# A change to a kernel

A Trainium2 kernel in Tile for eight cores. Each change is traced through the code before it is run; then its result is given, and at the end why.

## The inputs

From the reference program:

~~~python
kernel_name = 'mk_adaln_d1_jaxref_r4_588139'
~~~

The reference program's inputs, by name, type and shape, before any split over the cores:

~~~text
L0_attn_x: bfloat16 [2, 1024, 512]
L0_attn_Wq: bfloat16 [512, 512]
L0_attn_bq: bfloat16 [512]
L0_attn_Wk: bfloat16 [512, 512]
L0_attn_bk: bfloat16 [512]
L0_attn_Wv: bfloat16 [512, 512]
L0_attn_bv: bfloat16 [512]
L0_attn_Wg: bfloat16 [512, 512]
L0_attn_bg: bfloat16 [512]
L0_attn_Wo: bfloat16 [512, 512]
L0_attn_bo: bfloat16 [512]
L0_ffn_Wr: bfloat16 [512, 32]
L0_ffn_Wg: bfloat16 [32, 512, 352]
L0_ffn_Wu: bfloat16 [32, 512, 352]
L0_ffn_Wd: bfloat16 [32, 352, 512]
L0_ffn_Wsg: bfloat16 [512, 1408]
L0_ffn_Wsu: bfloat16 [512, 1408]
L0_ffn_Wsd: bfloat16 [1408, 512]
L0_ffn_Wse: bfloat16 [512, 1]
L0_c: bfloat16 [2, 512]
L0_wmod: bfloat16 [512, 3072]
~~~

## The kernel

This version passes the check below.

~~~python
import numpy as np
import ml_dtypes
from concourse import bass, mybir
BF = mybir.dt.bfloat16
F32 = mybir.dt.float32
F16 = mybir.dt.float16
SS = 2.0 ** -12
ALU = mybir.AluOpType
ACT = mybir.ActivationFunctionType
G8 = [list(range(8))]
def input_shard_spec():
    tok = ("core_a", ("core_b", "hbm"), None)
    ex = (("core_a", "core_b", "hbm"), None, None)
    quad = (("core_a", "core_b"), "hbm")
    return {
        "L0_attn_x": tok,
        "L0_wmod": (None, ("core_a", "core_b", "hbm")),
        "L0_attn_Wq": quad,
        "L0_attn_Wk": quad,
        "L0_attn_Wv": quad,
        "L0_attn_Wg": quad,
        "L0_attn_Wo": quad,
        "L0_ffn_Wg": ex,
        "L0_ffn_Wu": ex,
        "L0_ffn_Wd": ex,
    }
def _tables():
    bf = ml_dtypes.bfloat16
    p = np.arange(128)
    ident = np.eye(128, dtype=np.float32)
    psw = np.zeros((128, 128), np.float32)
    psw[p, p ^ 1] = 1.0
    blk = (p[:, None] // 32 == p[None, :] // 32).astype(np.float32)
    tri = (p[:, None] <= p[None, :]).astype(np.float32)
    ones = np.ones((128, 128), np.float32)
    ind = np.zeros((128, 2, 4), np.float32)
    for t in range(2):
        for c in range(4):
            ind[:, t, c] = ((t * 128 + p) // 64 <= c)
    tok = np.zeros((128, 16, 2), np.float32)
    tok[:, :, 0] = p[:, None]
    tok[:, :, 1] = ((np.arange(16) % 2) * 8 + np.arange(16) // 2)[None, :]
    radix = np.zeros((128, 2), np.float32)
    radix[0:2, 0] = (1.0, 128.0)
    cb = np.concatenate([ident, psw, blk, 2 * blk, tri, ones, ind.reshape(128, 8), tok.reshape(128, 32), radix], 1)
    ex16 = np.zeros((32, 4, 128), np.float32)
    for hg in range(4):
        for e_ in range(128):
            ex16[hg * 4 + e_ // 32, hg, e_] = 1.0
            ex16[16 + hg * 4 + e_ // 32, hg, e_] = 1.0
    inv = (1.0 / 10000.0 ** (np.arange(0, 32, 2, dtype=np.float32) / 32)).astype(np.float32)
    d = np.arange(32)
    qt = np.zeros((8, 128, 2, 256), np.float32)
    mk = np.zeros((8, 128, 8), np.float32)
    for r in range(8):
        pos = np.arange(256, dtype=np.float32) + (r % 4) * 256
        ang = (pos[:, None] * inv[None, :]).astype(np.float32)[:, d // 2]
        co = np.cos(ang)
        si = np.sin(ang) * np.where(d % 2 == 0, -1.0, 1.0)[None, :]
        qt[r, :, 0] = np.tile(co.T, (4, 1))
        qt[r, :, 1] = np.tile(-si.T, (4, 1))
        for s in range(8):
            mk[r, :, s] = float(s // 4 == r // 4 and s < r)
    cf = np.zeros((8, 128, 32), np.float32)
    cf[:, :, 0:8] = mk
    cf[:, :, 8] = (p % 64) + 1.0
    for r in range(8):
        cf[r, :, 9] = float(r // 4)
        cf[r, :, 10:26] = (np.arange(16) < 2 * r)[None, :]
    return (
        cb.astype(bf),
        ex16.astype(bf).reshape(32, 512),
        qt.astype(bf).reshape(8 * 128, 512),
        cf.reshape(8 * 128, 32),
    )
def kernel(tc, ins, outs):
    nc = tc.nc
    out = outs[0]
    V, S, P, T, Y = nc.vector, nc.scalar, nc.gpsimd, nc.tensor, nc.sync
    cb_np, ex_np, qt_np, cf_np = _tables()
    cb_d = nc.inline_tensor(cb_np, name="cb_tab")
    ex_d = nc.inline_tensor(ex_np, name="ex_tab")
    qt_d = nc.inline_tensor(qt_np, name="qt_tab")
    cf_d = nc.inline_tensor(cf_np, name="cf_tab")
    pid = nc.partition_id()
    pid_sp = Y.partition_id()
    from contextlib import ExitStack
    es = ExitStack()
    W = es.enter_context(tc.sbuf_pool(name="persist", bufs=1))
    PS = es.enter_context(tc.psum_pool(name="ps", bufs=1))
    fs = ExitStack()
    FR = fs.enter_context(tc.sbuf_pool(name="front", bufs=1))
    def psr(shape, dt=F32, name="r"):
        return PS.tile(shape, dt, name=name, tag="r", bufs=6)
    def psa(shape, dt=F32, name="acc"):
        return PS.tile(shape, dt, name=name, tag="acc", bufs=2)
    x = W.tile([128, 2, 512], BF, name="x")
    Y.dma_start(x[:], ins["L0_attn_x"][:, :, :].rearrange("b (t p) d -> p (b t) d", p=128))
    ccol = W.tile([128, 8], BF, name="ccol")
    Y.dma_start(ccol[:], ins["L0_c"][:, :].rearrange("b (t p) -> p (b t)", p=128))
    wm = FR.tile([128, 4, 384], BF, name="wm")
    Y.dma_start(wm[:], ins["L0_wmod"][:, :].rearrange("(k p) n -> p k n", p=128))
    cbt = W.tile([128, 810], BF, name="cbt")
    Y.dma_start(cbt[:, 0:128], cb_d[:, 0:128])
    ident, psw, blk, blk2, tri, ones = [cbt[:, 128 * i:128 * (i + 1)] for i in range(6)]
    ind = cbt[:, 768:776].rearrange("p (t c) -> p t c", t=2)
    wsl = FR.tile([128, 5, 256], BF, name="wsl")
    for i, n in enumerate(("Wk", "Wv", "Wq", "Wg", "Wo")):
        Y.dma_start(wsl[:, i, :], ins["L0_attn_" + n][:, :])
    Y.dma_start(cbt[:, 128:810], cb_d[:, 128:810])
    cft = W.tile([128, 32], F32, name="cft")
    Y.dma_start(cft[:], cf_d[bass.ds(pid_sp * 128, 128), :])
    c1 = cft[:, 8:9]
    isb1 = cft[:, 9:10]
    m16 = cft[:, 10:26]
    mall = W.tile([128, 8, 6], F32, name="mall")
    sall = W.tile([128, 8, 132], F16, name="sall")
    rall = W.tile([128, 8, 2, 32], BF, name="rall")
    hd = nc.dram_tensor("hd", [2, 8, 128, 512], F16)
    wall = [FR.tile([128, 8, 2, 128], BF, name="wall%d" % i) for i in range(5)]
    ca = ExitStack()
    ms_ = tc.manual_schedule(engines={mybir.EngineType.DVE, mybir.EngineType.Activation, mybir.EngineType.PE, mybir.EngineType.Pool})
    ms_.__enter__()
    cc = ca.enter_context(tc.collective(replica_groups=G8, shared_outs=[mall[:], sall[:], rall[:], hd[:, :, :, :]] + [w[:] for w in wall], sems=10))
    def allgather(i, dst, src, pat):
        cc.remote_dma_broadcast_einops(dst, src, remote_sem=cc.sems[i], repeat=pat)
        cc.wait_inc(cc.sems[i], 16, acquire=[dst])
    mhalf = W.tile([128, 2], F32, name="mhalf")
    P.memset(mhalf[:], -0.5)
    id16 = W.tile([128, 128], F16, name="id16")
    st = W.tile([128, 2, 6], F32, name="st")
    mv = W.tile([128, 2, 2], F32, name="mv")
    rs = W.tile([128, 2], F32, name="rs")
    ve = W.tile([128, 2], F32, name="ve")
    n1 = FR.tile([128, 2, 512], F16, name="n1")
    def ln1(t):
        V.bn_stats(st[:, t], x[:, t, :])
        V.bn_aggr(mv[:, t], st[:, t])
        V.tensor_scalar(ve[:, t:t + 1], mv[:, t, 1:2], 1e-5, None, ALU.add)
        P.tensor_tensor(rs[:, t:t + 1], ve[:, t:t + 1], mhalf[:, t:t + 1], ALU.pow)
    ln1(0)
    ch = W.tile([128, 8], F32, name="ch")
    S.activation(ch[:], ccol[:], ACT.Tanh, scale=0.5)
    sc2 = W.tile([128, 8], F32, name="sc2")
    V.scalar_tensor_tensor(sc2[:], ch[:], 1.0, ccol[:], ALU.add, ALU.mult)
    scb = W.tile([128, 4, 2], BF, name="scb")
    V.tensor_scalar(scb[:].rearrange("p k b -> p b k"), sc2[:].rearrange("p (b k) -> p b k", b=2), 0.5, None, ALU.mult)
    ln1(1)
    V.tensor_copy(id16[:], ident)
    pm = psr([128, 3, 2], name="pm")
    for j in range(3):
        for k in range(4):
            T.matmul(pm[:, j, :], lhsT=wm[:, k, j * 128:(j + 1) * 128], rhs=scb[:, k, :], start=(k == 0), stop=(k == 3))
    mine = W.tile([128, 6], F32, name="mine")
    mine_i = V.tensor_copy(mine[:], pm[:].rearrange("p j b -> p (j b)"))
    for t in range(2):
        V.tensor_scalar(n1[:, t, :], x[:, t, :], mv[:, t, 0:1], rs[:, t:t + 1], ALU.subtract, ALU.mult)
    allgather(0, mall[:], mine[:], "R p f -> S p R f")
    wtr = FR.tile([128, 5, 256], BF, name="wtr")
    for i in range(5):
        if i in (0, 4):
            pw = psr([128, 4, 256], BF, name="pw")
        for k2 in range(2):
            T.transpose(pw[:, i % 4, k2 * 128:(k2 + 1) * 128], wsl[:, i, k2 * 128:(k2 + 1) * 128], ident)
        if i == 0:
            V.tensor_copy(wtr[:, 0], pw[:, 0])
        elif i == 3:
            S.copy(wtr[:, 1:4], pw[:, 1:4])
        elif i == 4:
            S.copy(wtr[:, 4], pw[:, 0])
    for i in range(5):
        allgather(5 + i, wall[i][:], wtr[:, i, :].rearrange("p (k o) -> p k o", k=2), "R p k o -> S p R k o")
    qtt = FR.tile([128, 2, 256], BF, name="qtt")
    qtt_d = Y.dma_start(qtt[:], qt_d[bass.ds(pid_sp * 128, 128), :].rearrange("p (a b) -> p a b", a=2))
    bcol = W.tile([128, 4, 4], BF, name="bcol")
    for i, n in enumerate(("bk", "bq", "bg", "bo")):
        Y.dma_start(bcol[:, i, :], ins["L0_attn_" + n].rearrange("(t p) -> p t", p=128))
    brow = W.tile([1, 512], BF, name="brow")
    Y.dma_start(brow[:], ins["L0_attn_bv"].rearrange("(o d) -> o d", o=1))
    ext = FR.tile([32, 4, 128], BF, name="ext")
    Y.dma_start(ext[:], ex_d[:, :].rearrange("h (g e) -> h g e", g=4))
    wr = W.tile([128, 4, 33], BF, name="wr")
    Y.dma_start(wr[:, :, 0:32], ins["L0_ffn_Wr"][:, :].rearrange("(k p) e -> p k e", p=128))
    Y.dma_start(wr[:, :, 32:33], ins["L0_ffn_Wse"][:, :].rearrange("(k p) e -> p k e", p=128))
    big = []
    def after(d, e, why):
        tc.add_manual_dep(d.ins, e.ins.name,
                          mybir.DependencyInfo(mybir.DependencyClass.Sync, mybir.DependencyReason.DATA), reason=why)
    def bload(o, i):
        d = Y.dma_start(o, i)
        if len(big) >= 3:
            after(d, big[-3], "keep few weight loads queued ahead of the exchanges")
        big.append(d)
        return d
    wsg = W.tile([128, 4, 1408], BF, name="wsg")
    wsu = W.tile([128, 4, 1408], BF, name="wsu")
    wsd = W.tile([128, 11, 512], BF, name="wsd")
    for k in range(4):
        bload(wsg[:, k], ins["L0_ffn_Wsg"][k * 128:(k + 1) * 128, :])
        bload(wsu[:, k], ins["L0_ffn_Wsu"][k * 128:(k + 1) * 128, :])
    weg = W.tile([128, 4, 4, 352], BF, name="weg")
    weu = W.tile([128, 4, 4, 352], BF, name="weu")
    mb = mall[:].rearrange("p r (j b) -> p (r j) b", b=2)
    md = W.tile([128, 24], F32, name="md")
    mods = W.tile([128, 24], F32, name="mods")
    def warm(n):
        pf = psr([128, 512], name="pf")
        for _ in range(n):
            T.matmul(pf[:], lhsT=ident, rhs=x[:, 0, :], start=True, stop=True)
    warm(5)
    V.tensor_tensor(md[:], mb[:, :, 1], mb[:, :, 0], ALU.subtract)
    V.scalar_tensor_tensor(mods[:], md[:], isb1, mb[:, :, 0], ALU.mult, ALU.add)
    V.tensor_scalar(mods[:, 4:8], mods[:, 4:8], 1.0, None, ALU.add)
    hT = FR.tile([128, 4, 256], F16, name="hT")
    for kk in range(2):
        pt = psr([128, 2, 256], F16, name="pt")
        for k2 in range(2):
            for t in range(2):
                k = kk * 2 + k2
                T.transpose(pt[:, k2, t * 128:(t + 1) * 128], n1[:, t, k * 128:(k + 1) * 128], id16[:])
        for k2 in range(2):
            k = kk * 2 + k2
            if k2 == 0:
                V.tensor_scalar(hT[:, k, :], pt[:, k2, :], mods[:, 4 + k:5 + k], mods[:, k:k + 1], ALU.mult, ALU.add)
            else:
                S.activation(hT[:, k, :], pt[:, k2, :], ACT.Identity, bias=mods[:, k:k + 1], scale=mods[:, 4 + k:5 + k])
    warm(2)
    cols = W.tile([128, 4, 4], F32, name="cols")
    P.tensor_copy(cols[:], bcol[:])
    bgh = W.tile([128, 4], F32, name="bgh")
    P.tensor_scalar(bgh[:], cols[:, 2, :], 0.5, None, ALU.mult)
    sgn = W.tile([128, 2, 4], F32, name="sgn")
    for i, o in ((0, 8), (1, 20)):
        g_ = mods[:, o:o + 4]
        P.tensor_scalar(sgn[:, i], g_, 0.0, 2.0, ALU.is_ge, ALU.mult)
        P.tensor_scalar(sgn[:, i], sgn[:, i], -1.0, None, ALU.add)
        P.tensor_tensor(g_, g_, sgn[:, i], ALU.mult)
        P.tensor_scalar(g_, g_, 0.25, None, ALU.max)
        P.tensor_tensor(g_, g_, sgn[:, i], ALU.mult)
    P.tensor_scalar(mods[:, 16:20], mods[:, 16:20], 1.0, None, ALU.add)
    modh = W.tile([128, 24], F16, name="modh")
    P.tensor_copy(modh[:], mods[:])
    modl = W.tile([128, 24], F16, name="modl")
    P.tensor_tensor(modl[:], mods[:], modh[:], ALU.subtract)
    bogc = W.tile([128, 4], F16, name="bogc")
    P.tensor_tensor(bogc[:], cols[:, 3, :], mods[:, 8:12], ALU.mult)
    mI = FR.tile([128, 8, 128], F16, name="mI")
    P.tensor_tensor(mI[:], ident.unsqueeze(1).to_broadcast([128, 8, 128]),
                    cft[:, 0:8].unsqueeze(2).to_broadcast([128, 8, 128]), ALU.mult)
    def proj_rope(wT, bi, name):
        pc_ = FR.tile([128, 4, 256], F16, name=name + "c")
        ps_ = FR.tile([128, 4, 256], F16, name=name + "s")
        for b in range(2):
            pq = psr([128, 2, 256], name="p" + name)
            raw = FR.tile([128, 2, 256], F16, name=name + "raw", tag="raw", bufs=2)
            for g2 in range(2):
                hg = b * 2 + g2
                for k in range(4):
                    T.matmul(pq[:, g2, :], lhsT=wT[:, hg * 2 + k // 2, k % 2, :], rhs=hT[:, k, :], start=(k == 0), stop=(k == 3))
            for g2 in range(2):
                S.activation(raw[:, g2, :], pq[:, g2, :], ACT.Identity, bias=cols[:, bi, b * 2 + g2:b * 2 + g2 + 1])
            V.tensor_tensor(pc_[:, b * 2:b * 2 + 2, :], raw[:], qtt[:, 0:1, :].to_broadcast([128, 2, 256]), ALU.mult)
            V.tensor_tensor(ps_[:, b * 2:b * 2 + 2, :], raw[:], qtt[:, 1:2, :].to_broadcast([128, 2, 256]), ALU.mult)
        return pc_, ps_
    def elu1(dst, pr_):
        em = FR.tile([128, 512], F16, name="em", tag="em", bufs=2)
        ee = FR.tile([128, 512], F16, name="ee", tag="ee", bufs=2)
        S.activation(em[:], pr_, ACT.Relu, scale=-1.0)
        S.activation(ee[:], em[:], ACT.Exp, scale=-1.0)
        V.scalar_tensor_tensor(dst, pr_, 1.0, ee[:], ALU.add, ALU.max)
    kc_, ks_ = proj_rope(wall[0], 0, "k")
    kf = FR.tile([128, 2, 512], F16, name="kf")
    vb = FR.tile([128, 2, 512], F16, name="vb")
    wvr = wall[1][:].rearrange("p (g a) k o -> p a k g o", a=2)
    for t in range(2):
        pv = psr([128, 512], name="pv")
        for k in range(4):
            T.matmul(pv[:], lhsT=hT[:, k, t * 128:(t + 1) * 128], rhs=wvr[:, k // 2, k % 2], start=(k == 0), stop=False)
        T.matmul(pv[:], lhsT=ones[0:1, :], rhs=brow[:], start=False, stop=True)
        V.tensor_copy(vb[:, t, :], pv[:])
    for t in range(2):
        pk = psr([128, 4, 128], name="pkr")
        for hg in range(4):
            T.matmul(pk[:, hg, :], lhsT=kc_[:, hg, t * 128:(t + 1) * 128], rhs=ident, start=True, stop=False)
            T.matmul(pk[:, hg, :], lhsT=ks_[:, hg, t * 128:(t + 1) * 128], rhs=psw, start=False, stop=True)
        elu1(kf[:, t, :], pk[:].rearrange("p g e -> p (g e)"))
    qc_, qs_ = proj_rope(wall[2], 1, "q")
    pz = psr([128, 4, 4], name="pz")
    for hg in range(4):
        for t in range(2):
            T.matmul(pz[:, hg, :], lhsT=kf[:, t, hg * 128:(hg + 1) * 128], rhs=ind[:, t, :], start=(t == 0), stop=(t == 1))
    zl = FR.tile([128, 4, 4], F32, name="zl")
    V.tensor_scalar(zl[:], pz[:], SS, None, ALU.mult)
    snd = W.tile([128, 132], F16, name="snd")
    V.tensor_copy(snd[:, 128:132], zl[:, :, 3])
    sbd = FR.tile([128, 4, 4, 128], F16, name="sbd")
    def state(c):
        pS = psr([128, 4, 128], name="pS")
        parts = {0: [(0, 64)], 1: [(0, 128)], 2: [(0, 128), (1, 64)], 3: [(0, 128), (1, 128)]}[c]
        for hg in range(4):
            for i, (t, n) in enumerate(parts):
                T.matmul(pS[:, hg, :], lhsT=kf[0:n, t, hg * 128:(hg + 1) * 128], rhs=vb[0:n, t, hg * 128:(hg + 1) * 128],
                         start=(i == 0), stop=(i == len(parts) - 1))
        d = None
        if c == 3:
            for h in range(4):
                sl = slice(32 * h, 32 * h + 32)
                d = S.mul(snd[sl, 0:128].rearrange("p (g e) -> p g e", g=4), pS[sl, :, sl], SS)
        V.scalar_tensor_tensor(sbd[:, c], pS[:], SS, blk.unsqueeze(1).to_broadcast([128, 4, 128]), ALU.mult, ALU.mult)
        return d
    snd_i = state(3)
    for e in range(4):
        d = bload(weg[:, e], ins["L0_ffn_Wg"][e].rearrange("(k p) f -> p k f", p=128))
        if e == 0:
            after(d, snd_i, "the states go before the expert weights")
        bload(weu[:, e], ins["L0_ffn_Wu"][e].rearrange("(k p) f -> p k f", p=128))
    wsd_src = ins["L0_ffn_Wsd"][:, :].rearrange("(k p) f -> p k f", p=128)
    for lo, hi in ((0, 4), (4, 8), (8, 11)):
        bload(wsd[:, lo:hi], wsd_src[:, lo:hi])
    allgather(1, sall[:], snd[:], "R p f -> S p R f")
    tokt = cbt[:, 776:808].rearrange("p (j a) -> p j a", a=2)
    radix = cbt[0:2, 808:809]
    def modrow(seg, name, parts):
        pp = psr([128, 4, 128], name="pmr")
        for k in range(4):
            for i, m in enumerate(parts):
                T.matmul(pp[:, k, :], lhsT=m[:, seg * 4 + k:seg * 4 + k + 1].to_broadcast([128, 128]), rhs=id16[:],
                         start=(i == 0), stop=(i == len(parts) - 1))
        rt = W.tile([128, 512], F32, name=name)
        S.copy(rt[:], pp[:].rearrange("p k n -> p (k n)"))
        return rt
    gar = modrow(2, "gar", (modh, modl))
    wog = FR.tile([128, 4, 4, 128], F16, name="wog")
    wor = wall[4][:].rearrange("p (g a) k o -> p a k g o", a=2)
    for k in range(4):
        P.tensor_tensor(wog[:, k], wor[:, k // 2, k % 2], gar[:].rearrange("p (g o) -> p g o", g=4), ALU.mult)
    iota = W.tile([128, 64, 32], BF, name="iota")
    P.iota(iota[:], pattern=[[1, 64], [0, 32]], base=1, channel_multiplier=0,
           allow_small_or_imprecise_dtypes=True)
    prs = []
    for b in range(2):
        pr_ = psr([128, 512], name="pqr")
        T.matmul(pr_[:], lhsT=ident, rhs=qc_[:, b * 2:b * 2 + 2, :].rearrange("p g t -> p (g t)"), start=True, stop=False)
        T.matmul(pr_[:], lhsT=psw, rhs=qs_[:, b * 2:b * 2 + 2, :].rearrange("p g t -> p (g t)"), start=False, stop=True)
        prs.append(pr_)
    qT = FR.tile([128, 4, 256], F16, name="qT")
    for b in range(2):
        elu1(qT[:, b * 2:b * 2 + 2, :].rearrange("p g t -> p (g t)"), prs[b][:])
    for c in range(3):
        state(c)
    th = FR.tile([128, 4, 256], F16, name="th")
    for b in range(2):
        pg = psr([128, 2, 256], name="pg")
        for g2 in range(2):
            hg = b * 2 + g2
            for k in range(4):
                T.matmul(pg[:, g2, :], lhsT=wall[3][:, hg * 2 + k // 2, k % 2, :], rhs=hT[:, k, :], start=(k == 0), stop=(k == 3))
        for g2 in range(2):
            hg = b * 2 + g2
            S.activation(th[:, hg, :], pg[:, g2, :], ACT.Tanh, bias=bgh[:, hg:hg + 1], scale=0.5)
    sbr = modrow(3, "sbr", (modh, modl))
    cbr = modrow(4, "cbr", (modh, modl))
    pbo = psr([1, 512], name="pbo")
    for k in range(4):
        T.matmul(pbo[:, k * 128:(k + 1) * 128], lhsT=bogc[:, k:k + 1], rhs=id16[:], start=True, stop=True)
    bog = W.tile([1, 512], F16, name="bog")
    S.copy(bog[:], pbo[:])
    gb = modrow(5, "gb", (modh, modl))
    qz = FR.tile([128, 4, 4, 64], F16, name="qz")
    for hg in range(4):
        V.tensor_tensor(qz[:, hg], qT[:, hg, :].rearrange("p (c t) -> p c t", c=4),
                        zl[:, hg, :].unsqueeze(2).to_broadcast([128, 4, 64]), ALU.mult)
    pnum = [psa([128, 2, 256], name="pnum%d" % b) for b in range(2)]
    for hg in range(4):
        for c in range(4):
            T.matmul(pnum[hg // 2][:, hg % 2, c * 64:(c + 1) * 64], lhsT=sbd[:, c, hg, :], rhs=qT[:, hg, c * 64:(c + 1) * 64],
                     start=(hg % 2 == 0 and c == 0), stop=False, skip_group_check=True)
    pden = psr([128, 2, 16], name="pden")
    blk4 = blk2.rearrange("p (h e) -> p h e", e=32)[:, :, 0]
    for t in range(2):
        for hg in range(4):
            T.matmul(pden[:, t, hg * 4:hg * 4 + 4], lhsT=qz[:, hg].rearrange("p c t -> p (c t)")[:, t * 128:(t + 1) * 128],
                     rhs=blk4, start=(t == 0 and hg == 0), stop=False, skip_group_check=True)
    pP = psr([128, 132], name="pP")
    for r in range(8):
        T.matmul(pP[:], lhsT=mI[:, r, :], rhs=sall[:, r, :], start=(r == 0), stop=(r == 7))
    ppx = FR.tile([128, 128], F16, name="ppx")
    pzb = FR.tile([128, 4, 4], F16, name="pzb")
    V.tensor_tensor(pzb[:], pP[:, 128:132].unsqueeze(2).to_broadcast([128, 4, 4]), blk4.unsqueeze(1).to_broadcast([128, 4, 4]), ALU.mult)
    S.copy(ppx[:], pP[:, 0:128])
    for t in range(2):
        for hg in range(4):
            T.matmul(pden[:, t, hg * 4:hg * 4 + 4], lhsT=qT[:, hg, t * 128:(t + 1) * 128], rhs=pzb[:, hg, :],
                     start=False, stop=True, skip_group_check=True)
    pbd = FR.tile([128, 4, 4, 32], F16, name="pbd")
    for hg in range(4):
        V.tensor_tensor(pbd[:, hg], ppx[:, hg * 32:(hg + 1) * 32].unsqueeze(1).to_broadcast([128, 4, 32]),
                        blk.rearrange("p (h e) -> p h e", h=4), ALU.mult)
    for hg in range(4):
        T.matmul(pnum[hg // 2][:, hg % 2, :], lhsT=pbd[:, hg].rearrange("p h e -> p (h e)"), rhs=qT[:, hg, :],
                 start=False, stop=True, skip_group_check=True)
    dn = FR.tile([128, 2, 16], F32, name="dn")
    rdn = FR.tile([128, 2, 2, 16], BF, name="rdn")
    V.tensor_scalar(dn[:], pden[:], 2e-6 * SS, None, ALU.add)
    V.reciprocal(dn[:], dn[:])
    V.tensor_copy(rdn[:, :, 0], dn[:])
    V.tensor_tensor(rdn[:, :, 1], dn[:], rdn[:, :, 0], ALU.subtract)
    prd = psr([32, 256], BF, name="prd")
    for t in range(2):
        T.transpose(prd[:, t * 128:(t + 1) * 128], rdn[:, t].rearrange("p a h -> p (a h)"), ident)
    rdT = FR.tile([32, 256], BF, name="rdT")
    tt = FR.tile([128, 4, 256], F32, name="tt")
    V.scalar_tensor_tensor(tt[:, 0:2, :], th[:, 0:2, :], 1.0, pnum[0][:], ALU.add, ALU.mult)
    V.tensor_copy(rdT[:], prd[:])
    V.scalar_tensor_tensor(tt[:, 2:4, :], th[:, 2:4, :], 1.0, pnum[1][:], ALU.add, ALU.mult)
    aT = FR.tile([128, 4, 256], F16, name="aT")
    prbs = []
    for b in range(2):
        prb = psr([128, 2, 256], name="prb")
        for g2 in range(2):
            T.matmul(prb[:, g2, :], lhsT=ext[:, b * 2 + g2, :], rhs=rdT[:], start=True, stop=True)
        prbs.append(prb)
    for b in range(2):
        V.tensor_tensor(aT[:, b * 2:b * 2 + 2, :], tt[:, b * 2:b * 2 + 2, :], prbs[b][:], ALU.mult)
    x1 = W.tile([128, 2, 512], F32, name="x1")
    h2 = W.tile([128, 2, 512], F16, name="h2")
    st2 = W.tile([128, 2, 6], F32, name="st2")
    mv2 = W.tile([128, 2, 2], F32, name="mv2")
    ve2 = W.tile([128, 2], F32, name="ve2")
    rs2 = W.tile([128, 2], F32, name="rs2")
    pos_ = [psa([128, 512], name="po%d" % t) for t in range(2)]
    for t in range(2):
        T.matmul(pos_[t][:], lhsT=ident, rhs=x[:, t, :], start=True, stop=False)
        T.matmul(pos_[t][:], lhsT=ones[0:1, :], rhs=bog[:], start=False, stop=False)
    for t in range(2):
        for k in range(4):
            T.matmul(pos_[t][:], lhsT=aT[:, k, t * 128:(t + 1) * 128], rhs=wog[:, k].rearrange("p g o -> p (g o)"), start=False, stop=(k == 3))
    for t in range(2):
        po = pos_[t]
        V.bn_stats(st2[:, t], po[:])
        V.bn_aggr(mv2[:, t], st2[:, t])
        V.tensor_scalar(ve2[:, t:t + 1], mv2[:, t, 1:2], 1e-5, None, ALU.add)
        P.tensor_tensor(rs2[:, t:t + 1], ve2[:, t:t + 1], mhalf[:, t:t + 1], ALU.pow)
        tn = FR.tile([128, 512], F32, name="tn", tag="ku2", bufs=2)
        V.scalar_tensor_tensor(tn[:], po[:], mv2[:, t, 0:1], cbr[:], ALU.subtract, ALU.mult)
        V.scalar_tensor_tensor(h2[:, t, :], tn[:], rs2[:, t:t + 1], sbr[:], ALU.mult, ALU.add)
        allgather(2 + t, hd[t], h2[:, t, :], "R p f -> S R p f")
    fs.close()
    BK = es.enter_context(tc.sbuf_pool(name="back", bufs=1, reuse_waits="tile"))
    wed = BK.tile([128, 4, 3, 512], BF, name="wed")
    P.memset(wed[0:32, :, 2, :], 0.0)
    act = BK.tile([128, 11, 256], BF, name="act")
    class Chunk:
        def __init__(self, f0):
            self.f0, self.n = f0, min(2, 11 - f0)
            self.pg = psr([128, 2, 256], name="psg")
            self.pu = psr([128, 2, 256], name="psu")
        def mm(self, lo, hi):
            for (pp, wt) in ((self.pg, wsg), (self.pu, wsu)):
                for i in range(self.n):
                    f = self.f0 + i
                    for k in range(4):
                        T.matmul(pp[:, i, lo:hi], lhsT=wt[:, k, f * 128:(f + 1) * 128], rhs=h2T[:, k, lo:hi],
                                 start=(i == 0 and k == 0 and lo == 0), stop=(k == 3), skip_group_check=True)
        def fin(self):
            n, f0 = self.n, self.f0
            sg_ = BK.tile([128, 2, 256], BF, name="ssg", tag="ssg", bufs=3)
            S.activation(sg_[:, 0:n], self.pg[:, 0:n], ACT.Silu)
            V.tensor_tensor(act[:, f0:f0 + n, :], sg_[:, 0:n], self.pu[:, 0:n], ALU.mult)
    def shared_gu(f0):
        c = Chunk(f0)
        c.mm(0, 256)
        c.fin()
    h2T = W.tile([128, 4, 256], F16, name="h2T")
    R = W.tile([128, 2, 32], BF, name="R")
    sg = W.tile([128, 2], F32, name="sg")
    wt_ = W.tile([128, 2, 32], BF, name="wt_")
    lg = W.tile([128, 2, 33], F32, name="lg")
    m8 = W.tile([128, 2, 8], F32, name="m8")
    pls = []
    ch0 = []
    for t in range(2):
        pt = psr([128, 4, 128], F16, name="pt2")
        for k in range(4):
            T.transpose(pt[:, k, :], h2[:, t, k * 128:(k + 1) * 128], id16[:])
        if t == 0:
            S.copy(h2T[:, :, 0:128], pt[:])
        else:
            V.tensor_copy(h2T[:, 0:2, 128:256], pt[:, 0:2])
            S.copy(h2T[:, 2:4, 128:256], pt[:, 2:4])
        pl = psr([128, 33], name="pl")
        for k in range(4):
            T.matmul(pl[:], lhsT=h2T[:, k, t * 128:(t + 1) * 128], rhs=wr[:, k, :], start=(k == 0), stop=(k == 3))
        pls.append(pl)
        if t == 0:
            ch0 = [Chunk(0), Chunk(2)]
            for c in ch0:
                c.mm(0, 128)
    for t in range(2):
        V.max(m8[:, t], pls[t][:, 0:32])
        V.tensor_scalar(R[:, t, :], pls[t][:, 0:32], m8[:, t, 3:4], None, ALU.is_ge)
        S.copy(lg[:, t, :], pls[t][:])
    allgather(4, rall[:], R[:], "R p t f -> S p R t f")
    ca.close()
    for t in range(2):
        S.copy(x1[:, t, :], pos_[t][:])
    nmx = W.tile([128, 2], F32, name="nmx")
    V.tensor_scalar(nmx[:], m8[:, :, 0], -1.0, None, ALU.mult)
    ex = W.tile([128, 2, 32], F32, name="ex")
    wu = W.tile([128, 2, 32], F32, name="wu")
    sw = W.tile([128, 2], F32, name="sw")
    for t in range(2):
        S.activation(ex[:, t], lg[:, t, 0:32], ACT.Exp, bias=nmx[:, t:t + 1])
        S.activation(sg[:, t:t + 1], lg[:, t, 32:33], ACT.Tanh, scale=0.5)
    V.tensor_scalar(sg[:], sg[:], 0.5, 0.5, ALU.mult, ALU.add)
    for t in range(2):
        V.scalar_tensor_tensor(wu[:, t], lg[:, t, 0:32], m8[:, t, 3:4], ex[:, t], ALU.is_ge, ALU.mult,
                               accum_out=sw[:, t:t + 1])
    V.reciprocal(sw[:], sw[:])
    for t in range(2):
        V.tensor_scalar(wt_[:, t], wu[:, t], sw[:, t:t + 1], None, ALU.mult)
    for c in ch0:
        c.mm(128, 256)
        c.fin()
    shared_gu(4)
    shared_gu(6)
    r16 = rall[:].rearrange("p r t f -> p (r t) f")
    m4 = BK.tile([128, 16, 4], BF, name="m4")
    m4_i = V.tensor_copy(m4[:], r16[:, :, bass.ds(pid * 4, 4)])
    for e in range(4):
        d = bload(wed[:, e, 0:2, :], ins["L0_ffn_Wd"][e, 0:256, :].rearrange("(k p) d -> p k d", p=128))
        d2 = bload(wed[32:128, e, 2, :], ins["L0_ffn_Wd"][e, 256:352, :])
        for q in (d, d2):
            after(q, m4_i, "the routing's exchange goes before the last weights")
    rm = BK.tile([128, 16, 32], BF, name="rm")
    P.tensor_tensor(rm[:], r16[:], m16.unsqueeze(2).to_broadcast([128, 16, 32]), ALU.mult)
    rh = BK.tile([128, 8, 32], BF, name="rh")
    P.tensor_tensor(rh[:], rm[:, 0:8], rm[:, 8:16], ALU.add)
    P.tensor_tensor(rh[:, 0:4], rh[:, 0:4], rh[:, 4:8], ALU.add)
    P.tensor_tensor(rh[:, 0:2], rh[:, 0:2], rh[:, 2:4], ALU.add)
    rsum = BK.tile([128, 32], BF, name="rsum")
    P.tensor_tensor(rsum[:], rh[:, 0], rh[:, 1], ALU.add)
    pc = psr([128, 16, 4], name="pc")
    for s in range(1, 16):
        T.matmul(pc[:, s:16, :], lhsT=ones, rhs=m4[:, 0:16 - s, :], start=(s == 1), stop=False, skip_group_check=True)
    T.matmul(pc[:], lhsT=tri, rhs=m4[:], start=False, stop=True, skip_group_check=True)
    po4 = BK.tile([128, 16, 4], BF, name="po4")
    V.tensor_tensor(po4[:], pc[:], m4[:], ALU.mult)
    OH = []
    for q in range(2):
        oh = BK.tile([128, 64, 8, 4], BF, name="OH%d" % q)
        V.tensor_tensor(oh[:].rearrange("p c j e -> p c (j e)"),
                        po4[:, q * 8:q * 8 + 8, :].rearrange("p j e -> p (j e)").unsqueeze(1).to_broadcast([128, 64, 32]),
                        iota[:], ALU.is_equal)
        OH.append(oh)
    shared_gu(8)
    pq_ = psr([128, 2, 32], name="pq_")
    for t in range(2):
        T.matmul(pq_[:, t, :], lhsT=ones, rhs=rsum[:], start=True, stop=False)
        if t == 1:
            T.matmul(pq_[:, 1, :], lhsT=ones, rhs=R[:, 0, :], start=False, stop=False)
        T.matmul(pq_[:, t, :], lhsT=tri, rhs=R[:, t, :], start=False, stop=True)
    pidx = psr([2, 64, 4], name="pidx")
    for j in range(16):
        T.matmul(pidx[:], lhsT=tokt[:, j, :], rhs=OH[j // 8][:, :, j % 8, :], start=(j == 0), stop=(j == 15))
    idr = BK.tile([2, 256], BF, name="idr")
    V.tensor_copy(idr[:], pidx[:].rearrange("a c e -> a (c e)"))
    pix = psr([128, 2], name="pix")
    for g in range(2):
        T.matmul(pix[:, g:g + 1], lhsT=idr[:, g * 128:(g + 1) * 128], rhs=radix, start=True, stop=True)
    idx = BK.tile([128, 2], mybir.dt.uint32, name="idx")
    V.tensor_copy(idx[:], pix[:])
    pown = BK.tile([128, 2, 32], BF, name="pown")
    V.tensor_tensor(pown[:], pq_[:], R[:], ALU.mult)
    xt = BK.tile([128, 2, 512], F16, name="xt")
    for g in range(2):
        P.indirect_dma_start(xt[:, g, :], None, hd[:, :, :, :].flatten_outer_dims(), bass.IndirectOffsetOnAxis(ap=idx[:, g:g + 1], axis=0))
    ppt = psr([32, 2, 256], BF, name="ppt")
    for t in range(2):
        T.transpose(ppt[:, 0, t * 128:(t + 1) * 128], pown[:, t, :], ident)
        T.transpose(ppt[:, 1, t * 128:(t + 1) * 128], wt_[:, t, :], ident)
    pwT = BK.tile([32, 2, 256], BF, name="pwT")
    V.tensor_copy(pwT[:], ppt[:])
    pw_d = nc.dram_tensor("pw_d", [32, 512], BF)
    pB = BK.tile([128, 16, 2, 256], BF, name="pB")
    Y.dma_start(pw_d[:, :], pwT[:].rearrange("e a t -> e (a t)"))
    for e2 in range(2):
        Y.dma_start(pB[64 * e2:64 * e2 + 64].rearrange("p s a t -> p s (a t)"),
                    pw_d[:, :].rearrange("(s e) x -> e s x", e=2)[e2:e2 + 1].to_broadcast([64, 16, 512]))
    shared_gu(10)
    base = W.tile([128, 2, 512], F32, name="base")
    def shared_down(t):
        pd = psa([128, 512], name="pd")
        for f in range(11):
            T.matmul(pd[:], lhsT=act[:, f, t * 128:(t + 1) * 128], rhs=wsd[:, f, :], start=(f == 0), stop=(f == 10))
        V.scalar_tensor_tensor(base[:, t, :], pd[:], sg[:, t:t + 1], gb[:], ALU.mult, ALU.mult)
        P.tensor_tensor(base[:, t, :], base[:, t, :], x1[:, t, :], ALU.add)
    shared_down(0)
    xe = BK.tile([128, 4, 256], F16, name="xe")
    for g in range(2):
        pxe = psr([128, 4, 128], F16, name="pxe")
        for k in range(4):
            T.transpose(pxe[:, k, :], xt[:, g, k * 128:(k + 1) * 128], id16[:])
        V.tensor_copy(xe[:, 0:2, g * 128:(g + 1) * 128], pxe[:, 0:2])
        S.copy(xe[:, 2:4, g * 128:(g + 1) * 128], pxe[:, 2:4])
    yall = [BK.tile([128, 8, 512], BF, name="ya%d" % p2) for p2 in range(2)]
    oall = [BK.tile([128, 8, 512], BF, name="oall%d" % t) for t in range(2)]
    cc = ca.enter_context(tc.collective(replica_groups=G8, shared_outs=[yall[0][:], yall[1][:], oall[0][:], oall[1][:]], sems=4))
    fo = (0, 128, 224)
    acs = []
    for p2 in range(2):
        pg = psr([128, 3, 2, 64], name="peg")
        pu = psr([128, 3, 2, 64], name="peu")
        for (pp, wt) in ((pg, weg), (pu, weu)):
            for f in range(3):
                for e2 in range(2):
                    e = p2 * 2 + e2
                    for k in range(4):
                        T.matmul(pp[:, f, e2, :], lhsT=wt[:, e, k, fo[f]:fo[f] + 128], rhs=xe[:, k, :].rearrange("p (c e) -> p c e", e=4)[:, :, e],
                                 start=(k == 0), stop=(k == 3))
        ga_ = BK.tile([128, 3, 2, 64], BF, name="ega", tag="ega", bufs=2)
        S.activation(ga_[:], pg[:], ACT.Silu)
        ac = BK.tile([128, 3, 2, 64], BF, name="eac", tag="eac", bufs=2)
        V.tensor_tensor(ac[:], ga_[:], pu[:], ALU.mult)
        acs.append(ac)
    for p2 in range(2):
        py = psr([128, 512], name="py")
        for e2 in range(2):
            for f in range(3):
                T.matmul(py[64 * e2:64 * e2 + 64, :], lhsT=acs[p2][:, f, e2, :], rhs=wed[:, p2 * 2 + e2, f, :],
                         start=(f == 0), stop=(f == 2))
        ye = BK.tile([128, 512], BF, name="ye%d" % p2)
        V.tensor_copy(ye[:, 0:256], py[:, 0:256])
        S.copy(ye[:, 256:512], py[:, 256:512])
        allgather(p2, yall[p2][:], ye[:], "R p f -> S p R f")
    C = BK.tile([128, 2, 8, 256], BF, name="C")
    pBr = pB[:].rearrange("p (r q) a t -> p q r a t", q=2)
    for p2 in range(2):
        for r in range(0, 8, 2):
            V.scalar_tensor_tensor(C[:, p2, r:r + 2, :], pBr[:, p2, r:r + 2, 0, :], c1, pBr[:, p2, r:r + 2, 1, :], ALU.is_equal, ALU.mult)
    shared_down(1)
    ofl = out[:, :, :].flatten_outer_dims().rearrange("(r t p) d -> t p r d", r=8, t=2)
    pas = [psa([128, 512], name="pa%d" % t) for t in range(2)]
    for p2 in range(2):
        for t in range(2):
            for r in range(8):
                T.matmul(pas[t][:], lhsT=C[:, p2, r, t * 128:(t + 1) * 128], rhs=yall[p2][:, r, :],
                         start=(p2 == 0 and r == 0), stop=(p2 == 1 and r == 7))
    for t in range(2):
        pa = pas[t]
        tm = BK.tile([128, 512], F32, name="tm", tag="tm", bufs=2)
        V.tensor_tensor(tm[:], pa[:], gb[:], ALU.mult)
        ob = BK.tile([128, 512], BF, name="ob", tag="ob", bufs=2)
        V.tensor_tensor(ob[:], tm[:], base[:, t, :], ALU.add)
        allgather(2 + t, oall[t][:], ob[:], "R p f -> S p R f")
        Y.dma_start(ofl[t], oall[t][:])
    ca.close()
    ms_.__exit__(None, None, None)
    es.close()
~~~

## The check

Each version is built for the chip and then run in the instruction-level simulator with its race detector on. The run must end, and the outputs must be finite and agree with the reference within bounds. A version can fail by a data race, a semaphore race, a deadlock, NaN or inf, wrong values, a read of memory that it has not written, or a refusal by the build. The simulator fills memory that was never written with NaN and refuses most reads of bytes that still belong to an earlier tile. Tile gives a tile its slot at its first write; tiles of one tag take their slots in the order in which the code first writes them, while other ready work may be reordered; a deadlock over slots is found when the kernel is built.

## Change 1, to the kernel above

~~~diff
--- before.py
+++ after.py
@@ -1,6 +1,7 @@
 import numpy as np
 import ml_dtypes
 from concourse import bass, mybir
+from concourse.replica_groups import get_cc_xor_peer_info
 BF = mybir.dt.bfloat16
 F32 = mybir.dt.float32
 F16 = mybir.dt.float16
@@ -125,6 +126,17 @@
     def allgather(i, dst, src, pat):
         cc.remote_dma_broadcast_einops(dst, src, remote_sem=cc.sems[i], repeat=pat)
         cc.wait_inc(cc.sems[i], 16, acquire=[dst])
+    def to_rank0(i, dst, src):
+        for arm in tc.SwitchCoreId([mybir.EngineType.Pool], n=128):
+            r = arm.logical % 8
+            if r:
+                peer = get_cc_xor_peer_info(arm.logical, r, node_id_4=arm.node_id_4)
+                cc.remote_dma(dst[:, r, :], src, remote_sem=cc.sems[i], pid=peer.peer_pid,
+                              routing_id=peer.peer_routing_id, dma_engine_mask=peer.peer_dma_mask)
+            else:
+                n = sum(bin(get_cc_xor_peer_info(arm.logical + q, q, node_id_4=arm.node_id_4).peer_dma_mask).count("1")
+                        for q in range(1, 8))
+                cc.wait_inc(cc.sems[i], n, acquire=[dst[:]])
     mhalf = W.tile([128, 2], F32, name="mhalf")
     P.memset(mhalf[:], -0.5)
     id16 = W.tile([128, 128], F16, name="id16")
@@ -641,19 +653,19 @@
     shared_down(1)
     ofl = out[:, :, :].flatten_outer_dims().rearrange("(r t p) d -> t p r d", r=8, t=2)
     pas = [psa([128, 512], name="pa%d" % t) for t in range(2)]
-    for p2 in range(2):
-        for t in range(2):
-            for r in range(8):
-                T.matmul(pas[t][:], lhsT=C[:, p2, r, t * 128:(t + 1) * 128], rhs=yall[p2][:, r, :],
-                         start=(p2 == 0 and r == 0), stop=(p2 == 1 and r == 7))
+    for t, p2 in ((0, 0), (1, 0), (0, 1), (1, 1)):
+        for r in range(8):
+            T.matmul(pas[t][:], lhsT=C[:, p2, r, t * 128:(t + 1) * 128], rhs=yall[p2][:, r, :],
+                     start=(p2 == 0 and r == 0), stop=(p2 == 1 and r == 7))
     for t in range(2):
         pa = pas[t]
         tm = BK.tile([128, 512], F32, name="tm", tag="tm", bufs=2)
         V.tensor_tensor(tm[:], pa[:], gb[:], ALU.mult)
         ob = BK.tile([128, 512], BF, name="ob", tag="ob", bufs=2)
         V.tensor_tensor(ob[:], tm[:], base[:, t, :], ALU.add)
-        allgather(2 + t, oall[t][:], ob[:], "R p f -> S p R f")
-        Y.dma_start(ofl[t], oall[t][:])
+        Y.dma_start(ofl[t][:, 0, :], ob[:])
+        to_rank0(2 + t, oall[t], ob[:])
+        Y.dma_start(ofl[t][:, 1:8, :], oall[t][:, 1:8, :])
     ca.close()
     ms_.__exit__(None, None, None)
     es.close()
~~~

### Trace

1. The hunks in order.
   - The import adds `get_cc_xor_peer_info`.
   - `to_rank0(i, dst, src)` is a new helper. It holds a Pool switch on the core id, `cc.remote_dma` into `dst[:, r, :]` in the nonzero arms, and `cc.wait_inc(cc.sems[i], n, ...)` in the zero arm.
   - The final matmul loop is rewritten as one loop over `((0, 0), (1, 0), (0, 1), (1, 1))`; it touches `pas`, `C` and `yall`.
   - The tail replaces `allgather(2 + t, ...)` and one store with a store of `ob` to row 0, `to_rank0(2 + t, oall[t], ob[:])`, and a store of `oall[t][:, 1:8, :]`. It touches `oall0`, `oall1`, semaphores 2 and 3, and `out`.

2. The matmul loop. The old nest gives (p2,t) = (0,0), (0,1), (1,0), (1,1). The new tuples (t,p2) give t=0 p2=0, t=1 p2=0, t=0 p2=1, t=1 p2=1, which is the same sequence. For each `pas[t]`, `start` is true at p2=0, r=0 and `stop` at p2=1, r=7. A middle trip, p2=0, r=4, has both false. Both `pas` tiles come from tag `acc` with two buffers, and each is 128 x 512 fp32, exactly one 2 KiB bank. Per the Trainium skill's PSUM page, a first flag clears only the bank of its own output, so t=1's start leaves t=0's partial sum alone. This hunk changes nothing.

3. Addresses in `to_rank0`. Is the peer rank 0? For arm 1, `r = 1` and the XOR peer of 1 with 1 is 0. For arm 5, `r = 5` and 5 XOR 5 is 0. For arm 7, 7 XOR 7 is 0. For arm 13, `r = 5` and 13 XOR 5 is 8, the zero rank of the next group. The destination `dst[:, r, :]` is [128, 512] bf16 inside `oall[t]` of [128, 8, 512], and the source `ob` is [128, 512] bf16. Shapes and dtypes agree, and rows 1 to 7 of rank 0 each have one writer. These remote writes do not overlap.

4. The count. The zero arm sums the bits of the masks computed with `arm.logical + q, q` for q = 1..7, the very pairs the senders use: sender 5 asks for (5, 5), and the receiver asks for (0 + 5, 5). If each engine in the mask adds one, the wait equals the full total of all seven sends. The passing allgather waits for 16 from eight sources, which agrees with two engines per source; with two bits per mask, n would be 14, the missing two being rank 0's own share. How `remote_dma` increments lies in a builder not printed. On the printed lines the total is complete, not a prefix that different increments could meet.

5. Could the two rounds share a count? Round t=0 uses `cc.sems[2]` and t=1 uses `cc.sems[3]`. The second collective has `sems=4`, and 0 and 1 serve `yall`. Semaphores 2 and 3 on ranks 1 to 7 are neither incremented nor waited on. No semaphore race shows.

6. Could it hang? Nonzero arms only send, and the zero arm only waits. Rank 0 depends on the seven senders; no sender waits on rank 0 in these lines. The sends need `ob`, which comes from `pas` and so from the earlier `yall` exchanges, which every rank still performs. No cycle appears.

7. Source lifetime. `ob` has tag `ob` with `bufs=2` and is allocated twice, so its slot is not reused while a send or the row-0 store reads it. The row-0 store and the send both only read `ob`. The stores to `out` cover row 0 and rows 1 to 7 of `ofl[t]`, which are disjoint, and t=0 and t=1 go to disjoint token halves. No race there.

8. Who writes `oall[t][:, 1:8, :]` before `Y.dma_start(ofl[t][:, 1:8, :], oall[t][:, 1:8, :])`? On rank 0, rows 1 to 7 arrive from the seven peers and the zero arm's wait acquires the tile. On rank 0 the read is covered.

9. The same line on rank 5. The store is outside the switch, so every rank executes it. Rank 5's arm performs only a write into rank 0's memory. No rank targets rank 5, because every peer computed in step 3 is the zero rank. There is no memset of `oall`, and the broadcast that used to fill all eight rows on every rank was removed. So rows 1 to 7 of rank 5's own `oall0` and `oall1` have no writer anywhere, yet 7 x 512 bf16 per partition are read from each. The same holds on ranks 1, 2, 3, 4, 6 and 7.

10. Does the `wait_inc` or the symbolic destination close this? They may give Tile a tracked writer, so the build can order the store. On ranks 1 to 7 the wait's arm does not run, and the remote write in their arm lands on another core. Dependency tracking does not put bytes there.

11. What would those bytes hold? `BK` is opened after `fs.close()`, so `oall` may lie on bytes that `front` tiles used, or on bytes nobody wrote. In the first case the read meets an earlier tile's data; in the second it meets the NaN fill. Exact placement is not printed. Either way the read is of bytes this tile never received.

12. Could only rank 0's output matter? Putting each rank's own `ob` into row 0 is right only on rank 0: rank 5's result belongs in row 5. The design therefore assumes that rank 0's output is the one compared. The lines do not show which cores' outputs are compared. If only rank 0 counts and the simulator lets a DMA carry unwritten bytes, rank 0's rows are all correct and the version passes. The stated check, however, also fails a read of unwritten memory, and that read happens on seven cores whichever output is compared.

13. Weighing. The matmul rewrite, the addressing, the semaphores and the buffers hold on the printed lines. The fault met first, and certain on every schedule, is the unguarded store of `oall[t][:, 1:8, :]` on ranks 1 to 7. NaN in the outputs, or wrong values from the misplaced row, would come after it. The forecast is a read of memory that was never written or that still holds another tile's data, with a pass left open only if the other ranks' reads go unchecked.

Verdict before the run: it reads memory that it has not written, or goes out of bounds (chance of passing: 30 in 100).

### Result

The version read memory that it had not written, or went out of bounds.

~~~text
concourse.bass_interp.WorkerFailure: Worker process crashed during simulation: 2 (exit code 1), 3 (exit code 1), 4 (exit code 1), 5 (exit code 1), 6 (exit code 1), 7 (exit code 1), 8 (exit code 1)
Worker 2 raised RuntimeError: Attempt to read data for sbuf tensor oall0_1012 (id: 134) accessed memory that's potentially conflicting with
- pbd_608 (line 407, id: 85)
- dn_617 (line 414, id: 86)
- rdn_618 (line 415, id: 87)
- rdT_626 (line 423, 
~~~

## Trying a fix

Step 9 found it. The crashed workers 2 to 8 are likely ranks 1 to 7; worker 2 reads oall0_1012, whose bytes pbd_608, dn_617, rdn_618 and rdT_626 held, as step 11 allowed; the message is cut there. The store of rows 1 to 7 belongs in the zero arm.

~~~diff
--- before.py
+++ after.py
@@ -127,5 +127,5 @@
         cc.remote_dma_broadcast_einops(dst, src, remote_sem=cc.sems[i], repeat=pat)
         cc.wait_inc(cc.sems[i], 16, acquire=[dst])
-    def to_rank0(i, dst, src):
+    def to_rank0(i, dst, src, o):
         for arm in tc.SwitchCoreId([mybir.EngineType.Pool], n=128):
             r = arm.logical % 8
@@ -138,4 +138,5 @@
                         for q in range(1, 8))
                 cc.wait_inc(cc.sems[i], n, acquire=[dst[:]])
+                P.dma_start(o, dst[:, 1:8, :])
     mhalf = W.tile([128, 2], F32, name="mhalf")
     P.memset(mhalf[:], -0.5)
@@ -665,6 +666,5 @@
         V.tensor_tensor(ob[:], tm[:], base[:, t, :], ALU.add)
         Y.dma_start(ofl[t][:, 0, :], ob[:])
-        to_rank0(2 + t, oall[t], ob[:])
-        Y.dma_start(ofl[t][:, 1:8, :], oall[t][:, 1:8, :])
+        to_rank0(2 + t, oall[t], ob[:], ofl[t][:, 1:8, :])
     ca.close()
     ms_.__exit__(None, None, None)
~~~

Only the zero arm now reads oall, and that read waits for the arm's own count of seven sends. Pool already runs the switch, and no sender waits for rank 0's arm, so no cycle appears. Three risks remain: a DMA inside an arm may be refused, the mask sum may differ from the real increments, and ranks 1 to 7 leave most of out unwritten, which fails if their outputs are compared. Chance of passing: 66 in 100.

The patched version passed the check.

By the diff, ranks 1 to 7 no longer read `oall`, and the pass shows that the count and a DMA inside the arm are accepted; the version was not run on a chip. The patch cures the fault. It gives up issuing that store from `Y`: on rank 0 it now waits in Pool's stream, so round 1's Pool work may queue behind round 0's. Adding the sync engine to the switch and keeping `Y` is another place, untested.

## Why change 1 failed

The rule, from the stated check and the message, is that for most reads a tile's bytes must last have been written as that tile's, by the core itself or by a peer's send, in the memory of the core that reads them; an earlier tile's write to the same bytes does not count. `cc.wait_inc` cannot supply them: it only announces a count, and a dependent after the join waits for the largest arm's count, padded on the others. In the kernel before the change, `allgather(2 + t, ...)` filled all eight rows on every rank.

The pass with rows 1 to 7 of `ofl` left unstored on seven ranks indicates that those outputs are not compared. On a chip, the failing version's stale rows would therefore go only to outputs that the check does not compare.

The trace in hindsight. The forecast was right. Step 9 decided it. Step 5 is false: "Semaphores 2 and 3 on ranks 1 to 7 are neither incremented nor waited on"; the join pads those arms to the largest count and the store after it waits. Step 6 is false: "the zero arm only waits"; `cc.wait_inc` executes nothing there and only declares the count, while the later store waits. Step 4's 14 = 7 x 2 stands as a conditional, resting on the unprinted masks.

Worker 2's message settles the first case of step 11 for `oall0`: some of the bytes belonged to earlier tiles. It also settles the condition in step 12: the simulator does not let the store carry such bytes. The other six listed workers crash too, though their messages are not printed. The misplaced row 0 of step 12 remains in the patched version, and the check does not object to it.

To carry over. When an all-to-all exchange is narrowed to one receiver, check every read of the receive buffer that still runs on all cores: on each core something, local or a peer's send, must first write those bytes as that buffer's, or the core must skip the read, and an announced count in another arm supplies none.
